# A change to a kernel

A Trainium2 kernel in raw Bass for eight cores. Each change is traced through the code before it is run; then its result is given, and at the end why.

## The inputs

From the reference program:

~~~python
kernel_name = 'mk_dlrm_tower_d1_rec_r8_51d1a9'
~~~

The reference program's inputs, by name, type and shape, before any split over the cores:

~~~text
dense_ctx: float32 [512, 16]
ids: int32 [512, 8]
tbl_0: float32 [1250, 1024]
tbl_1: float32 [1250, 1024]
tbl_2: float32 [1250, 1024]
tbl_3: float32 [1250, 1024]
tbl_4: float32 [12500, 1024]
tbl_5: float32 [1250, 1024]
tbl_6: float32 [1250, 1024]
tbl_7: float32 [1250, 1024]
W_top1: float32 [1040, 512]
b_top1: float32 [512]
W_top2: float32 [512, 256]
b_top2: float32 [256]
W_top3: float32 [256, 1]
L0_rec_Wn1: float32 [1024, 1024]
L0_rec_bn1: float32 [1024]
L0_rec_Wn2: float32 [1024, 1024]
L0_rec_bn2: float32 [1024]
L0_rec_Wa1: float32 [2048, 1024]
L0_rec_ba1: float32 [1024]
L0_rec_Wa2: float32 [1024, 1024]
L0_rec_ba2: float32 [1024]
L0_rec_Wo1: float32 [2048, 1024]
L0_rec_bo1: float32 [1024]
L0_rec_Wo2: float32 [1024, 1024]
L0_rec_bo2: float32 [1024]
L0_rec_not_idx: int32 [2]
L0_rec_and_pairs: int32 [2, 2]
L0_rec_or_pairs: int32 [1, 2]
~~~

## The kernel

This version passes the check below. Parts that the changes do not touch are left out, as marked.

~~~python
from contextlib import ExitStack
import concourse.bass as bass
from concourse import mybir
ALU = mybir.AluOpType
ACT = mybir.ActivationFunctionType
AX = mybir.AxisListType
F32 = mybir.dt.float32
F32R = mybir.dt.float32r
I32 = mybir.dt.int32
CORES = 8
P = 128
R = 512 // CORES
H = 1024
KT = H // P
KH = KT // 2
NF = 8
NPAIR = 6
NG = NF // 2
NE = NF + 2
D1, D2, DC = 512, 256, 16
BANK = 512
SQ = 32
HALVES = ((0, KH), (KH, KH))
QUARTERS = ((0, KH), (KT, KH), (KH, KH), (KT + KH, KH))
def by_rows(layer, parts):
    return [(layer, k, n, c, BANK) for k, n in parts for c in (0, BANK)]
UNITS = (by_rows("n1", HALVES) + by_rows("n2", HALVES) + by_rows("a1", QUARTERS) + by_rows("o1", QUARTERS)
# ... lines 28 to 33 left out
N_UNIT = len(UNITS)
FIRST = {name: [v[0] for v in UNITS].index(name) for name in ("n1", "n2", "a1", "o1", "a2", "o2", "t1", "t2")}
U_N1, U_N2, U_A1, U_O1, U_A2, U_O2, U_T1, U_T2 = FIRST.values()
SPLIT = [u for u in range(N_UNIT) if UNITS[u][0] not in ("t1", "t2")]
U_Z = (U_O2 + 2, U_O2 + 4, SPLIT[-1])
Z_PARTS = ((0, 4), (4, 2), (6, 2))
UNIT = KHUNIT = KH * BANK
RAW_RING = 9
HI_RING = 4
TOP_AT = 20
def split_no(u):
    return SPLIT.index(u)
def unit_columns(u):
    return UNITS[u][2] * UNITS[u][4]
B_N1, B_N2, B_A1, B_O1, B_A2, B_O2 = range(6)
SEL_N1, SEL_N2, SEL_A1, SEL_O1, SEL_Z = range(5)
N_SEL = 5
EXTRA_ROWS = 6
LO_AT = 32
EK = LO_AT + EXTRA_ROWS
X_W = H
X_TIMES = X_W
X_COLS = X_TIMES + 2 * N_SEL
TOP_K = DC + 1
T_1, T_2, T_IN = 0, D1, D1 + D2
T_COLS = T_IN + R
I_IDS = 0
I_OFFS = I_IDS + NG
I_FIELD = I_OFFS + NG
I_MINE = I_FIELD + NF
I_COLS = I_MINE + 1
C_IDENT, C_SUM = 0, P
C_FIELD_NO = C_SUM + R
C_SECOND = C_FIELD_NO + NF
C_W3 = C_SECOND + 1
C_COLS = C_W3 + D2 // P
WARM_UP = 36
def program(nc, table, ints, consts, extras, top, stream, out):
    V = table.shape[0]
    with ExitStack() as ctx:
        used = [(nc.sbuf_base + 63) // 64 * 64]
        def place(name, shape, dt, at=None):
            size = 4
            for n in shape[1:]:
                size *= n
            if at is None:
                at = used[0]
                used[0] += (size + 31) // 32 * 32
            return nc.alloc_sbuf_tensor_at(name, shape, dt, offset=at)
        def area(size):
            at = used[0]
            used[0] += size
            return at
# ... lines 87 to 96 left out
        rest = e_rows[0]
        or1 = place("or1", [P, 2, KT, 2, R], F32R)
        entries = place("entries", [P, KT, NE, R], F32)
        rows_a = place("rows_a", [P, H], F32)
        rows_b = place("rows_b", [P, H], F32, at_rows[2])
        t_rows = place("t_rows", [P, H], F32)
        at_st = area(3 * KT * 2 * R * 4)
        and2 = place("and2", [P, KT, 2, R], F32R, at_st)
        or2 = place("or2", [P, KT, 2, R], F32R, at_st + KT * 2 * R * 4)
        z = place("z", [P, KT, R], F32, at_st + 2 * KT * 2 * R * 4)
        extras_raw = place("extras_raw", [EK, X_COLS], F32, at_st)
        top_sb = place("top_sb", [TOP_K, T_COLS], F32)
        h1 = place("h1", [P, D1 // P, R], F32)
        h2 = place("h2", [P, D2 // P, R], F32)
        ex = place("ex", [EK, X_W], F32R)
        sel = place("sel", [EK, N_SEL, P], F32R)
        con = place("con", [P, C_COLS], F32)
        y_row = place("y_row", [1, R], F32)
        ints_i = place("ints_i", [P, I_COLS], I32)
        ints_f = place("ints_f", [P, I_COLS], F32)
        e_idx = place("e_idx", [P, NG], I32)
        slot_n0 = place("slot_n0", [P, NPAIR], F32)
        slot_n1 = place("slot_n1", [P, NPAIR], F32)
# ... lines 120 to 135 left out
        w_rest = place("w_rest", [P, NG], F32)
# ... lines 137 to 143 left out
        nc.sbuf_tensor("fence", [P, used[0] - nc.sbuf_base], mybir.dt.uint8).__enter__()
        acc = [ctx.enter_context(nc.psum_tensor(f"acc{i}", [P, H], F32)) for i in range(2)]
        tps = [ctx.enter_context(nc.psum_tensor(f"tps{i}", [P, KT, P], F32)) for i in range(2)]
        def halved(h):
            return slice(h * KH, (h + 1) * KH)
        sums = [[t[:, h * KH:h * KH + KH // 2, :].rearrange("p k (j b) -> p (k j) b", j=2) for h in range(2)] for t in tps]
        h1_ps = [acc[1][:, (f // 2) * BANK + f % 2 * R:(f // 2) * BANK + f % 2 * R + R] for f in range(D1 // P)]
        z_ps = [acc[0][:, 0:BANK], acc[0][:, BANK:BANK + BANK // 2], tps[0][:, KH:KH + 2, :].rearrange("p k c -> p (k c)")]
        z_tps = [tps[0][:, 0:2, :].rearrange("p k (j b) -> p (k j) b", j=2), tps[1][:, 0, :].rearrange("p (k b) -> p k b", k=2),
                 tps[0][:, 2, :].rearrange("p (k b) -> p k b", k=2)]
        h2_ps = [tps[1][:, KH, f * R:f * R + R] for f in range(D2 // P)]
        y_ps = tps[1][0:1, 1, 0:R]
        ident = con[:, C_IDENT:C_IDENT + P]
        half_sum = con[:, C_SUM:C_SUM + R]
        field_no = con[:, C_FIELD_NO:C_FIELD_NO + NF]
        pair_fields = ints_f[:, I_FIELD + 2:I_FIELD + NF]
        n0, n1 = ints_f[:, I_FIELD:I_FIELD + 1], ints_f[:, I_FIELD + 1:I_FIELD + 2]
        def sem(name):
            return ctx.enter_context(nc.semaphore(name))
        ints_in, consts_in, top_in = sem("ints_in"), sem("consts_in"), sem("top_in")
        extras_zero, extras_in = sem("extras_zero"), sem("extras_in")
        raw_in = [sem(f"raw_in{i}") for i in range(RAW_RING)]
        hi_set, lo_set, unit_used = sem("hi_set"), sem("lo_set"), sem("unit_used")
        extras_hi, extras_lo = sem("extras_hi"), sem("extras_lo")
        prep, idx_set, entry_set = sem("prep"), sem("idx_set"), sem("entry_set")
        rows_in = [sem(f"rows_in{g}") for g in range(NG)]
        rest_weights, rest_added = sem("rest_weights"), sem("rest_added")
        emb_tp, emb_set = sem("emb_tp"), [sem("emb_set0"), sem("emb_set1")]
        x_hi, x_lo = sem("x_hi"), sem("x_lo")
        n1_rows, hid_tp, hid_hi, hid_lo = sem("n1_rows"), sem("hid_tp"), sem("hid_hi"), sem("hid_lo")
        n2_rows, t_tp, t_set = sem("n2_rows"), sem("t_tp"), [sem("t_set0"), sem("t_set1")]
        slot_hi, slot_lo = sem("slot_hi"), sem("slot_lo")
        a1_rows, and_tp, and_hi, and_lo = sem("a1_rows"), sem("and_tp"), sem("and_hi"), sem("and_lo")
        o1_rows, or_tp, or_hi, or_lo = sem("o1_rows"), sem("or_tp"), sem("or_hi"), sem("or_lo")
        z_rows, z_tp, z_set = sem("z_rows"), sem("z_tp"), sem("z_set")
        h1_done, h1_set, h2_done, h2_set = sem("h1_done"), sem("h1_set"), sem("h2_done"), sem("h2_set")
        y_done, y_set, stored = sem("y_done"), sem("y_set"), sem("stored")
        HI, LO = 0, 1
        block = ctx.enter_context(nc.Block())
        @block.sync
        def _(sp):
            sp.dma_start(ints_i[:], ints).then_inc(ints_in, 16)
            at = 0
            for u in range(N_UNIT):
                n = unit_columns(u)
                if u in (1, 2):
                    sp.wait_ge(rows_in[u - 1], 16)
                if u >= RAW_RING:
                    sp.wait_ge(unit_used, u - RAW_RING + 1)
                sp.dma_start(w_raw[:, u % RAW_RING, 0:n],
                             stream[at:at + P * n].rearrange("(p c) -> p c", p=P)).then_inc(raw_in[u % RAW_RING], 16)
                at += P * n
                if u == TOP_AT:
                    sp.dma_start(top_sb[:], top).then_inc(top_in, 16)
            sp.wait_ge(stored, 16)
        @block.gpsimd
        def _(pool):
            pool.memset(extras_raw[0:LO_AT, :], 0.0).then_inc(extras_zero, 1)
            pool.wait_ge(idx_set, 1)
            for g in range(NG):
                pool.indirect_dma_start(e_rows[g][:], None, table, bass.IndirectOffsetOnAxis(ap=e_idx[:, g:g + 1], axis=0),
                                        bounds_check=V - 1, oob_is_err=False).then_inc(rows_in[g], 16)
        @block.tensor
        def _(pe):
            def bank(a, b):
                return acc[a][:, b * BANK:(b + 1) * BANK]
            def part_of(x, part, k0):
                return lambda i: x[:, part, k0 + i, :]
            def both_of(x, k0):
                return lambda i: x[:, k0 + i].rearrange("p j b -> p (j b)")
            def hi_pass(u, dst, x_of, stop=False):
                pe.wait_ge(hi_set, split_no(u) + 1)
                _, _, tiles, _, n = UNITS[u]
                for i in range(tiles):
                    ins = pe.matmul(dst, x_of(i), w_hi[:, split_no(u) % HI_RING, i * n:(i + 1) * n], start=False, stop=stop and i == tiles - 1)
                return ins
            def lo_pass(u, dst, x_of, stop=False):
                pe.wait_ge(lo_set, split_no(u) + 1)
                _, _, tiles, _, n = UNITS[u]
                for i in range(tiles):
                    ins = pe.matmul(dst, x_of(i), w_lo[:, u % RAW_RING, i * n:(i + 1) * n], start=False, stop=stop and i == tiles - 1)
                return ins
            def bias(dst, n, b, kind, start=True):
                pe.matmul(dst, sel[:, kind, :], ex[:, b * BANK:b * BANK + n], start=start, stop=False)
            def transposes(tp, rows, h, done):
                for k in range(h * KH, (h + 1) * KH):
                    ins = pe.transpose(tp[:, k, :], rows[:, k * P:(k + 1) * P], ident)
                ins.then_inc(done, 1)
            def summed_transposes(dst, rows, done):
                for k in range(KH):
                    ins = pe.matmul(dst[:, k, :], rows[:, k * P:(k + 1) * P], half_sum, start=True, stop=True)
                ins.then_inc(done, 1)
            def busy(n):
                for _ in range(n):
                    pe.transpose(tps[1][:, KT - 1, :], ident, ident)
            pe.wait_ge(consts_in, 16)
            busy(WARM_UP)
            for g in range(NG):
                pe.wait_ge(rows_in[g], 16)
                for h in range(2):
                    if g >= 2:
                        pe.wait_ge(emb_set[h], g - 1)
                    transposes(tps[g % 2], e_rows[g], h, emb_tp)
            pe.wait_ge(extras_lo, 1)
            for b in range(2):
                bias(bank(0, b), BANK, b, SEL_N1)
                bias(bank(1, b), BANK, b, SEL_N2)
            for i in range(4):
# ... lines 252 to 258 left out
                pe.wait_ge(x_lo, 2 * h + 2)
                hi_pass(u, bank(0, b), part_of(x, LO, h * KH), h == 1).then_inc(unit_used, 1)
            for i in range(4):
                u, h, b = U_N2 + i, i // 2, i % 2
# ... lines 263 to 273 left out
                pe.wait_ge(hid_lo, h + 1)
                hi_pass(u, bank(1, b), part_of(hid, LO, h * KH), h == 1).then_inc(unit_used, 1)
            for i in range(8):
                u, q, b = U_A1 + i, i // 2, i % 2
# ... lines 278 to 284 left out
                pe.wait_ge(slot_lo, 2 * q + 2)
                hi_pass(u, bank(0, b), part_of(xs, LO, k0), q == 3).then_inc(unit_used, 1)
            for b in range(2):
                bias(bank(1, b), BANK, b, SEL_O1)
            for i in range(8):
                u, q, b = U_O1 + i, i // 2, i % 2
                pe.wait_ge(slot_hi, 9 + q % 2)
                pe.wait_ge(slot_lo, 9 + q % 2)
                xs = both_of(or1[:, q % 2], q // 2 * KH)
                hi_pass(u, bank(1, b), xs)
                lo_pass(u, bank(1, b), xs, q == 3).then_inc(unit_used, 1)
                if i in (1, 2):
                    pe.wait_ge(a1_rows, i)
                    summed_transposes(sums[0][i - 1], rows_a[:, (i - 1) * BANK:i * BANK], and_tp)
            pe.matmul(z_ps[0], sel[:, SEL_Z, :], ex[:, 0:BANK], start=True, stop=False)
            pe.matmul(z_ps[1], sel[:, SEL_Z, :], ex[:, BANK:BANK + BANK // 2], start=True, stop=False)
            pe.wait_ge(and_lo, 2)
            pe.matmul(z_ps[2], sel[:, SEL_Z, :], ex[:, BANK + BANK // 2:H], start=True, stop=False)
            for i in range(4):
                u, h, b = U_A2 + i, i // 2, i % 2
                pe.wait_ge(and_hi, h + 1)
                pe.wait_ge(and_lo, h + 1)
                xs = both_of(and2, h * KH)
                if b == 0:
                    hi_pass(u, z_ps[0], xs)
                    lo_pass(u, z_ps[0], xs).then_inc(unit_used, 1)
                else:
                    pe.wait_ge(hi_set, split_no(u) + 1)
                    for k in range(KH):
                        for c in range(2):
                            at = k * BANK + c * BANK // 2
                            pe.matmul(z_ps[1 + c], xs(k), w_hi[:, split_no(u) % HI_RING, at:at + BANK // 2], start=False, stop=False)
                    pe.wait_ge(lo_set, split_no(u) + 1)
                    for k in range(KH):
                        for c in range(2):
                            at = k * BANK + c * BANK // 2
                            ins = pe.matmul(z_ps[1 + c], xs(k), w_lo[:, u % RAW_RING, at:at + BANK // 2], start=False, stop=False)
                    ins.then_inc(unit_used, 1)
                if i in (1, 2):
                    pe.wait_ge(o1_rows, i)
                    summed_transposes(sums[1][i - 1], rows_b[:, (i - 1) * BANK:i * BANK], or_tp)
            pe.wait_ge(top_in, 16)
            for f in range(D1 // P):
                pe.matmul(h1_ps[f], top_sb[:, T_1 + f * P:T_1 + (f + 1) * P], top_sb[:, T_IN:T_IN + R], start=f % 2 == 0, stop=False)
            def o2_unit(u):
                _, k0, tiles, c0, n = UNITS[u]
                pe.wait_ge(or_hi, k0 // KH + 1)
                pe.wait_ge(or_lo, k0 // KH + 1)
                part = 0 if c0 < BANK else 1 if c0 == BANK else 2
                hi_pass(u, z_ps[part], both_of(or2, k0))
                lo_pass(u, z_ps[part], both_of(or2, k0), u in U_Z).then_inc(unit_used, 1)
            def t1_unit(u):
                _, k0, tiles, _, _ = UNITS[u]
                pe.wait_ge(raw_in[u % RAW_RING], 16 * (u // RAW_RING + 1))
                for k in range(k0, k0 + tiles):
                    for f in range(D1 // P):
                        at = (k - k0) * D1 + f * P
                        ins = pe.matmul(h1_ps[f], w_raw[:, u % RAW_RING, at:at + P], z[:, k, :], start=False, stop=k == KT - 1 and f % 2 == 1)
                        if k == KT - 1 and f == 1:
                            ins.then_inc(h1_done, 1)
                return ins
            def z_transposes(part):
                k0, tiles = Z_PARTS[part]
                pe.wait_ge(z_rows, part + 1)
                for k in range(tiles):
                    ins = pe.matmul(z_tps[part][:, k, :], rows_a[:, (k0 + k) * P:(k0 + k + 1) * P], half_sum, start=True, stop=True)
                ins.then_inc(z_tp, 1)
# ... lines 352 to 369 left out
            for u in (U_T2, U_T2 + 1):
                pe.wait_ge(raw_in[u % RAW_RING], 16 * (u // RAW_RING + 1))
                pe.wait_ge(h1_set, u - U_T2 + 1)
                for i in range(2):
                    for f in range(D2 // P):
                        ins = pe.matmul(h2_ps[f], w_raw[:, u % RAW_RING, i * D2 + f * P:i * D2 + (f + 1) * P], h1[:, 2 * (u - U_T2) + i, :],
                                        start=False, stop=u == N_UNIT - 1 and i == 1 and f == D2 // P - 1)
            ins.then_inc(h2_done, 1)
            pe.wait_ge(h2_set, 1)
            for f in range(D2 // P):
                ins = pe.matmul(y_ps, con[:, C_W3 + f:C_W3 + f + 1], h2[:, f, :], start=f == 0, stop=f == D2 // P - 1)
            ins.then_inc(y_done, 1)
        @block.scalar
        def _(act):
            act.dma_start(con[:], consts).then_inc(consts_in, 16)
            act.dma_start(extras_raw[LO_AT:EK, :], extras).then_inc(extras_in, 16)
            act.wait_ge(extras_zero, 1)
            act.dma_start(extras_raw[0:EXTRA_ROWS, :], extras).then_inc(extras_in, 16)
            def weights_hi(u):
                act.wait_ge(raw_in[u % RAW_RING], 16 * (u // RAW_RING + 1))
                if split_no(u) >= HI_RING:
                    act.wait_ge(unit_used, SPLIT[split_no(u) - HI_RING] + 1)
                n = unit_columns(u)
                act.copy(w_hi[:, split_no(u) % HI_RING, 0:n], w_raw[:, u % RAW_RING, 0:n]).then_inc(hi_set, 1)
            def read_out(rows, a, b, func, after, ready):
                cols = slice(b * BANK, (b + 1) * BANK)
                act.wait_ge(unit_used, after)
                act.activation(rows[:, cols], acc[a][:, cols], func).then_inc(ready, 1)
            def entry_hi(dst, entry, tiles, ready):
                act.copy(dst, entries[:, tiles, bass.ds(entry, 1), :]).then_inc(ready, 1)
            def halves_of(x):
                return x[:, HI].rearrange("p k (j b) -> p k j b", j=2)
            act.wait_ge(extras_in, 32)
            act.copy(ex[:], extras_raw[:, 0:X_W])
            act.copy(sel[:].rearrange("p s (j b) -> p (s j) b", j=2),
                     extras_raw[:, X_TIMES:X_COLS].unsqueeze(2).broadcast_to([EK, 2 * N_SEL, R])).then_inc(extras_hi, 1)
            weights_hi(0)
            act.wait_ge(ints_in, 16)
            field = [act.value_load(ints_i[0:1, I_FIELD + j:I_FIELD + j + 1], min_val=0, max_val=NF - 1) for j in range(2)]
            act.wait_ge(entry_set, 1)
            slot = [act.value_load(slot_entry[0:1, s:s + 1], min_val=0, max_val=NE - 1) for s in range(NPAIR)]
            for g in range(NG):
                act.wait_ge(emb_tp, 2 * g + 1)
                act.copy(entries[:, halved(0), 2 * g:2 * g + 2, :].rearrange("p k j b -> p k (j b)"),
                         tps[g % 2][:, halved(0), :]).then_inc(emb_set[0], 1)
            for h in range(2):
                act.wait_ge(emb_set[h], NG)
                for j in range(2):
                    entry_hi(halves_of(x)[:, halved(h), j:j + 1, :], field[j], halved(h), x_hi)
                weights_hi(1 + h)
            act.wait_ge(emb_tp, 2)
            act.wait_ge(rest_weights, 1)
            act.activation(rest[:], rest[:], ACT.Copy, scale=w_rest[:, 0:1]).then_inc(rest_added, 1)
            weights_hi(3)
            weights_hi(4)
            read_out(rows_a, 0, 0, ACT.Relu, U_N1 + 3, n1_rows)
            weights_hi(5)
            act.wait_ge(hid_tp, 1)
            act.copy(hid[:, HI, halved(0), :], tps[0][:, halved(0), :]).then_inc(hid_hi, 1)
            read_out(rows_a, 0, 1, ACT.Relu, U_N1 + 4, n1_rows)
            weights_hi(6)
            weights_hi(7)
            act.wait_ge(hid_tp, 2)
            act.copy(hid[:, HI, halved(1), :], tps[0][:, halved(1), :]).then_inc(hid_hi, 1)
            weights_hi(8)
            weights_hi(9)
            read_out(t_rows, 1, 0, ACT.Tanh, U_N2 + 3, n2_rows)
            weights_hi(10)
            act.wait_ge(t_tp, 1)
            act.copy(entries[:, halved(0), NF:NE, :].rearrange("p k j b -> p k (j b)"), tps[1][:, halved(0), :]).then_inc(t_set[0], 1)
            act.wait_ge(t_set[0], 1)
            for j in range(2):
                entry_hi(halves_of(and1[0])[:, halved(0), j:j + 1, :], slot[2 * j], halved(0), slot_hi)
# ... lines 443 to 445 left out
            weights_hi(11)
            act.wait_ge(t_set[1], 1)
            for g in range(2):
                for j in range(2):
                    entry_hi(halves_of(and1[g])[:, halved(1), j:j + 1, :], slot[2 * j + g], halved(1), slot_hi)
                weights_hi(12 + g)
            for j in range(2):
                entry_hi(or1[:, j, :, HI:HI + 1, :], slot[4 + j], slice(0, KT), slot_hi)
                weights_hi(14 + j)
            weights_hi(16)
            weights_hi(17)
            for b in range(2):
                read_out(rows_a, 0, b, ACT.Relu, U_A1 + 7 + b, a1_rows)
                weights_hi(18 + b)
            for h in range(2):
                act.wait_ge(and_tp, h + 1)
                act.copy(and2[:, halved(h), HI, :], sums[0][h]).then_inc(and_hi, 1)
                weights_hi(20 + h)
            for u in range(22, U_A2 + 2):
                weights_hi(u)
            for b in range(2):
                if b == 0:
                    act.wait_ge(rest_added, NG)
                read_out(rows_b, 1, b, ACT.Copy, U_O1 + 7 + b, o1_rows)
                weights_hi(U_A2 + 2 + b)
            for h in range(2):
                act.wait_ge(or_tp, h + 1)
                act.activation(or2[:, halved(h), HI, :], sums[1][h], ACT.Relu).then_inc(or_hi, 1)
                weights_hi(U_O2 + h)
            for u in range(U_O2 + 2, U_T1):
                weights_hi(u)
            def z_copy(part):
                k0, tiles = Z_PARTS[part]
                act.wait_ge(z_tp, part + 1)
                act.copy(z[:, k0:k0 + tiles, :], z_tps[part]).then_inc(z_set, 1)
            z_copy(0)
            for u in range(U_T1 + 2, U_Z[2] + 1):
                weights_hi(u)
            z_copy(1)
            z_copy(2)
            for h in range(2):
                act.wait_ge(h1_done, h + 1)
                act.activation(h1[:, 2 * h:2 * h + 2, :], acc[1][:, h * BANK:h * BANK + 2 * R].rearrange("p (f b) -> p f b", f=2),
                               ACT.Relu).then_inc(h1_set, 1)
            act.wait_ge(h2_done, 1)
            act.activation(h2[:], tps[1][:, KH, :].rearrange("p (f b) -> p f b", f=2), ACT.Relu).then_inc(h2_set, 1)
            act.wait_ge(y_done, 1)
            act.copy(y_row[:], y_ps).then_inc(y_set, 1)
            act.wait_ge(y_set, 1)
            act.dma_start(out.rearrange("b o -> o b"), y_row[:]).then_inc(stored, 16)
        @block.vector
        def _(dve):
            links = [0]
            def link(ins):
                links[0] += 1
                ins.then_inc(prep, 1)
                dve.wait_ge(prep, links[0])
            def weights_lo(u):
                dve.wait_ge(hi_set, split_no(u) + 1)
                n = unit_columns(u)
                dve.tensor_tensor(w_lo[:, u % RAW_RING, 0:n], w_raw[:, u % RAW_RING, 0:n], w_hi[:, split_no(u) % HI_RING, 0:n].bitcast(F32),
                                  ALU.subtract).then_inc(lo_set, 1)
            def entry_lo(dst, hi, entry, tiles, ready):
                dve.tensor_tensor(dst, entries[:, tiles, bass.ds(entry, 1), :], hi.bitcast(F32), ALU.subtract).then_inc(ready, 1)
            def halves_of(x, part):
                return x[:, part].rearrange("p k (j b) -> p k j b", j=2)
            def add_rest(n):
                dve.wait_ge(rest_added, n)
                if n < NG:
                    dve.wait_ge(rows_in[n], 16)
                else:
                    dve.wait_ge(n2_rows, 2)
                rows, w = (e_rows[n], w_rest[:, n:n + 1]) if n < NG else (t_rows, w_t)
                dve.scalar_tensor_tensor(out=rest[:], in0=rows[:], scalar=w[:, 0:1], in1=rest[:],
                                         op0=ALU.mult, op1=ALU.add).then_inc(rest_added, 1)
            dve.wait_ge(ints_in, 16)
            dve.tensor_tensor(e_idx[:], ints_i[:, I_IDS:I_IDS + NG], ints_i[:, I_OFFS:I_OFFS + NG], ALU.add).then_inc(idx_set, 1)
            link(dve.tensor_copy(ints_f[:], ints_i[:]))
            dve.tensor_scalar(slot_n0[:], pair_fields, n0, None, ALU.is_equal)
# ... lines 525 to 550 left out
            by_pair = alone[:].rearrange("p (g j) -> p g j", j=2)
            dve.tensor_tensor(w_t[:], t_sum[:], t_once[:], ALU.mult)
            dve.tensor_copy(w_rest[0:R, :], by_pair[0:R, :, 0])
            dve.tensor_copy(w_rest[R:P, :], by_pair[R:P, :, 1]).then_inc(rest_weights, 1)
            dve.wait_ge(rest_weights, 1)
            field = [dve.value_load(ints_i[0:1, I_FIELD + j:I_FIELD + j + 1], min_val=0, max_val=NF - 1) for j in range(2)]
            dve.wait_ge(entry_set, 1)
            slot = [dve.value_load(slot_entry[0:1, s:s + 1], min_val=0, max_val=NE - 1) for s in range(NPAIR)]
            dve.wait_ge(extras_hi, 1)
            dve.tensor_tensor(ex[LO_AT:EK, :], extras_raw[LO_AT:EK, 0:X_W], ex[LO_AT:EK, :].bitcast(F32),
                              ALU.subtract).then_inc(extras_lo, 1)
            weights_lo(0)
            for g in range(NG):
                dve.wait_ge(emb_tp, 2 * g + 2)
                dve.tensor_copy(entries[:, halved(1), 2 * g:2 * g + 2, :].rearrange("p k j b -> p k (j b)"),
                                tps[g % 2][:, halved(1), :]).then_inc(emb_set[1], 1)
            for h in range(2):
                dve.wait_ge(emb_set[h], NG)
                for j in range(2):
                    dve.wait_ge(x_hi, 2 * h + j + 1)
                    entry_lo(halves_of(x, LO)[:, halved(h), j:j + 1, :], halves_of(x, HI)[:, halved(h), j:j + 1, :],
                             field[j], halved(h), x_lo)
                weights_lo(1 + h)
            weights_lo(3)
            add_rest(1)
            weights_lo(4)
            add_rest(2)
            weights_lo(5)
            dve.wait_ge(hid_hi, 1)
            dve.tensor_tensor(hid[:, LO, halved(0), :], tps[0][:, halved(0), :], hid[:, HI, halved(0), :].bitcast(F32),
                              ALU.subtract).then_inc(hid_lo, 1)
            weights_lo(6)
            add_rest(3)
            weights_lo(7)
            dve.wait_ge(hid_hi, 2)
            dve.tensor_tensor(hid[:, LO, halved(1), :], tps[0][:, halved(1), :], hid[:, HI, halved(1), :].bitcast(F32),
                              ALU.subtract).then_inc(hid_lo, 1)
            weights_lo(8)
            weights_lo(9)
            weights_lo(10)
            def and_lo_part(g, h):
                for j in range(2):
                    dve.wait_ge(slot_hi, 4 * h + 2 * g + j + 1)
                    entry_lo(halves_of(and1[g], LO)[:, halved(h), j:j + 1, :], halves_of(and1[g], HI)[:, halved(h), j:j + 1, :],
                             slot[2 * j + g], halved(h), slot_lo)
            and_lo_part(0, 0)
            and_lo_part(1, 0)
            dve.wait_ge(t_tp, 2)
            dve.tensor_copy(entries[:, halved(1), NF:NE, :].rearrange("p k j b -> p k (j b)"), tps[1][:, halved(1), :]).then_inc(t_set[1], 1)
            dve.wait_ge(t_set[1], 1)
            weights_lo(11)
            for g in range(2):
                and_lo_part(g, 1)
                weights_lo(12 + g)
            for j in range(2):
                dve.wait_ge(slot_hi, 9 + j)
                entry_lo(or1[:, j, :, LO:LO + 1, :], or1[:, j, :, HI:HI + 1, :], slot[4 + j], slice(0, KT), slot_lo)
                weights_lo(14 + j)
            for u in range(16, 20):
                weights_lo(u)
            for h in range(2):
                dve.wait_ge(and_hi, h + 1)
                dve.tensor_tensor(and2[:, halved(h), LO, :], sums[0][h], and2[:, halved(h), HI, :].bitcast(F32),
                                  ALU.subtract).then_inc(and_lo, 1)
                weights_lo(20 + h)
            weights_lo(22)
            add_rest(NG)
            for u in range(23, U_A2 + 4):
                weights_lo(u)
            for h in range(2):
                dve.wait_ge(or_hi, h + 1)
                dve.scalar_tensor_tensor(out=or2[:, halved(h), LO, :], in0=sums[1][h], scalar=0.0,
                                         in1=or2[:, halved(h), HI, :].bitcast(F32), op0=ALU.max, op1=ALU.subtract).then_inc(or_lo, 1)
                weights_lo(U_O2 + h)
            weights_lo(U_O2 + 2)
            weights_lo(U_O2 + 3)
            def z_read_out(part):
                k0, tiles = Z_PARTS[part]
                cols = slice(k0 * P, (k0 + tiles) * P)
                dve.wait_ge(unit_used, U_Z[part] + 1)
                dve.scalar_tensor_tensor(out=rows_a[:, cols], in0=z_ps[part], scalar=inv_count[:, 0:1], in1=rest[:, cols],
                                         op0=ALU.mult, op1=ALU.add).then_inc(z_rows, 1)
            dve.wait_ge(rest_added, NG + 1)
            z_read_out(0)
            weights_lo(U_O2 + 4)
# ... lines 636 to 639 left out
def kernel(**inputs):
# ... lines 641 to 644 left out
    tables = [a[f"tbl_{f}"] for f in range(NF)]
    offsets = np.cumsum([0] + [t.shape[0] for t in tables[:-1]])
    rec = {n: a["L0_rec_" + n] for n in ("Wn1", "bn1", "Wn2", "bn2", "Wa1", "ba1", "Wa2", "ba2", "Wo1", "bo1", "Wo2", "bo2")}
    fields = np.concatenate([a["L0_rec_not_idx"], a["L0_rec_and_pairs"].reshape(-1), a["L0_rec_or_pairs"].reshape(-1)])
    def by_place(v):
        return np.concatenate([v[:, 0::2], v[:, 1::2]], axis=0)
    second = np.repeat(np.arange(2), R)[:, None]
    consts = np.concatenate([np.eye(P), np.tile(np.eye(R), (2, 1)), np.tile(np.arange(NF), (P, 1)), second,
                             a["W_top3"].reshape(-1, P).T], axis=1).astype(np.float32)
    times = np.zeros((EXTRA_ROWS, N_SEL, 2), np.float32)
    for kind, row in ((SEL_N1, B_N1), (SEL_N2, B_N2), (SEL_A1, B_A1)):
        times[row, kind, :] = 1
    for kind, row, n in ((SEL_O1, B_O1, 1), (SEL_Z, B_A2, 2), (SEL_Z, B_O2, 1)):
        times[row, kind, 0] = n
    biases = np.zeros((EXTRA_ROWS, H), np.float32)
    for row, b in ((B_N1, rec["bn1"]), (B_N2, rec["bn2"]), (B_A1, rec["ba1"]), (B_O1, rec["bo1"]), (B_A2, rec["ba2"]),
                   (B_O2, rec["bo2"])):
        biases[row] = b
    top = np.zeros((TOP_K, T_IN), np.float32)
    top[:DC, T_1:T_1 + D1], top[DC, T_1:T_1 + D1], top[DC, T_2:T_2 + D2] = a["W_top1"][H:], a["b_top1"], a["b_top2"]
    weights = {"n1": rec["Wn1"], "n2": rec["Wn2"], "a1": rec["Wa1"], "o1": rec["Wo1"], "a2": rec["Wa2"], "o2": rec["Wo2"],
               "t1": a["W_top1"][:H], "t2": a["W_top2"]}
    parts = [weights[name][k * P:(k + n) * P, c:c + m].reshape(n, P, m).transpose(1, 0, 2).reshape(-1) for name, k, n, c, m in UNITS]
    shared = {
        "table": np.concatenate(tables), "consts": consts, "stream": np.concatenate(parts),
        "extras": np.concatenate([biases, times.reshape(EXTRA_ROWS, -1)], axis=1),
    }
    in_maps = []
    for c in range(CORES):
        rows = slice(c * R, (c + 1) * R)
        ids = a["ids"][rows]
        in_maps.append({
            **shared,
            "ints": np.concatenate([by_place(ids), by_place(np.tile(offsets, (R, 1))), np.tile(fields, (P, 1)),
                                    np.repeat(fields[:2], R)[:, None]], axis=1).astype(ids.dtype),
            "top": np.concatenate([top, np.concatenate([a["dense_ctx"][rows].T, np.ones((1, R), np.float32)])], axis=1),
        })
    nc = bacc.Bacc("TRN2", target_bir_lowering=False, num_devices=1)
    order = ("table", "ints", "consts", "extras", "top", "stream")
    args = [nc.dram_tensor(n, in_maps[0][n].shape, mybir.dt.from_np(in_maps[0][n].dtype), kind="ExternalInput").ap() for n in order]
    out = nc.dram_tensor("out", (R, 1), F32, kind="ExternalOutput").ap()
# ... lines 686 to 689 left out
~~~

## The check

Each version is built for the chip and then run in the instruction-level simulator with its race detector on. The run must end, and the outputs must be finite and agree with the reference within bounds. A version can fail by a data race, a semaphore race, a deadlock, NaN or inf, wrong values, a read of memory that it has not written, or a refusal by the build. The simulator fills memory that was never written with NaN and refuses most reads of bytes that still belong to an earlier tile.

## Change 1, to the kernel above

~~~diff
--- before.py
+++ after.py
@@ -48,12 +48,12 @@
 B_N1, B_N2, B_A1, B_O1, B_A2, B_O2 = range(6)
 SEL_N1, SEL_N2, SEL_A1, SEL_O1, SEL_Z = range(5)
 N_SEL = 5
-EXTRA_ROWS = 6
-LO_AT = 32
-EK = LO_AT + EXTRA_ROWS
+N_BIAS = 6
+EK = 2 * N_BIAS
 X_W = H
 X_TIMES = X_W
-X_COLS = X_TIMES + 2 * N_SEL
+X_LESS = X_TIMES + 2 * N_SEL
+X_COLS = X_LESS + 1
 TOP_K = DC + 1
 T_1, T_2, T_IN = 0, D1, D1 + D2
 T_COLS = T_IN + R
@@ -108,6 +108,7 @@
         top_sb = place("top_sb", [TOP_K, T_COLS], F32)
         h1 = place("h1", [P, D1 // P, R], F32)
         h2 = place("h2", [P, D2 // P, R], F32)
+        ex_hi = place("ex_hi", [EK, X_W], F32R)
         ex = place("ex", [EK, X_W], F32R)
         sel = place("sel", [EK, N_SEL, P], F32R)
         con = place("con", [P, C_COLS], F32)
@@ -147,12 +148,12 @@
         def halved(h):
             return slice(h * KH, (h + 1) * KH)
         sums = [[t[:, h * KH:h * KH + KH // 2, :].rearrange("p k (j b) -> p (k j) b", j=2) for h in range(2)] for t in tps]
-        h1_ps = [acc[1][:, (f // 2) * BANK + f % 2 * R:(f // 2) * BANK + f % 2 * R + R] for f in range(D1 // P)]
-        z_ps = [acc[0][:, 0:BANK], acc[0][:, BANK:BANK + BANK // 2], tps[0][:, KH:KH + 2, :].rearrange("p k c -> p (k c)")]
-        z_tps = [tps[0][:, 0:2, :].rearrange("p k (j b) -> p (k j) b", j=2), tps[1][:, 0, :].rearrange("p (k b) -> p k b", k=2),
+        h1_ps = [tps[1][:, f // 2 * KH, f % 2 * R:f % 2 * R + R] for f in range(D1 // P)]
+        z_ps = [acc[0][:, 0:BANK], acc[0][:, BANK:BANK + BANK // 2], acc[1][:, 0:BANK // 2]]
+        z_tps = [tps[0][:, 0:2, :].rearrange("p k (j b) -> p (k j) b", j=2), tps[0][:, KH, :].rearrange("p (k b) -> p k b", k=2),
                  tps[0][:, 2, :].rearrange("p (k b) -> p k b", k=2)]
-        h2_ps = [tps[1][:, KH, f * R:f * R + R] for f in range(D2 // P)]
-        y_ps = tps[1][0:1, 1, 0:R]
+        h2_ps = [acc[1][:, BANK + f * R:BANK + f * R + R] for f in range(D2 // P)]
+        y_ps = acc[1][0:1, BANK + P:BANK + P + R]
         ident = con[:, C_IDENT:C_IDENT + P]
         half_sum = con[:, C_SUM:C_SUM + R]
         field_no = con[:, C_FIELD_NO:C_FIELD_NO + NF]
@@ -161,7 +162,7 @@
         def sem(name):
             return ctx.enter_context(nc.semaphore(name))
         ints_in, consts_in, top_in = sem("ints_in"), sem("consts_in"), sem("top_in")
-        extras_zero, extras_in = sem("extras_zero"), sem("extras_in")
+        extras_in = sem("extras_in")
         raw_in = [sem(f"raw_in{i}") for i in range(RAW_RING)]
         hi_set, lo_set, unit_used = sem("hi_set"), sem("lo_set"), sem("unit_used")
         extras_hi, extras_lo = sem("extras_hi"), sem("extras_lo")
@@ -198,7 +199,6 @@
             sp.wait_ge(stored, 16)
         @block.gpsimd
         def _(pool):
-            pool.memset(extras_raw[0:LO_AT, :], 0.0).then_inc(extras_zero, 1)
             pool.wait_ge(idx_set, 1)
             for g in range(NG):
                 pool.indirect_dma_start(e_rows[g][:], None, table, bass.IndirectOffsetOnAxis(ap=e_idx[:, g:g + 1], axis=0),
@@ -296,10 +296,15 @@
                 if i in (1, 2):
                     pe.wait_ge(a1_rows, i)
                     summed_transposes(sums[0][i - 1], rows_a[:, (i - 1) * BANK:i * BANK], and_tp)
-            pe.matmul(z_ps[0], sel[:, SEL_Z, :], ex[:, 0:BANK], start=True, stop=False)
-            pe.matmul(z_ps[1], sel[:, SEL_Z, :], ex[:, BANK:BANK + BANK // 2], start=True, stop=False)
-            pe.wait_ge(and_lo, 2)
-            pe.matmul(z_ps[2], sel[:, SEL_Z, :], ex[:, BANK + BANK // 2:H], start=True, stop=False)
+                if i == 3:
+                    for c in range(2):
+                        pe.matmul(z_ps[c], sel[:, SEL_Z, :], ex[:, c * BANK:c * BANK + (BANK, BANK // 2)[c]], start=True, stop=False)
+                if i == 5:
+                    pe.wait_ge(top_in, 16)
+                    for h in range(2):
+                        pe.wait_ge(t_set[h], 1)
+                    for f in range(D1 // P):
+                        pe.matmul(h1_ps[f], top_sb[:, T_1 + f * P:T_1 + (f + 1) * P], top_sb[:, T_IN:T_IN + R], start=f % 2 == 0, stop=False)
             for i in range(4):
                 u, h, b = U_A2 + i, i // 2, i % 2
                 pe.wait_ge(and_hi, h + 1)
@@ -309,6 +314,9 @@
                     hi_pass(u, z_ps[0], xs)
                     lo_pass(u, z_ps[0], xs).then_inc(unit_used, 1)
                 else:
+                    if h == 0:
+                        pe.wait_ge(o1_rows, 1)
+                        pe.matmul(z_ps[2], sel[:, SEL_Z, :], ex[:, BANK + BANK // 2:H], start=True, stop=False)
                     pe.wait_ge(hi_set, split_no(u) + 1)
                     for k in range(KH):
                         for c in range(2):
@@ -321,11 +329,9 @@
                             ins = pe.matmul(z_ps[1 + c], xs(k), w_lo[:, u % RAW_RING, at:at + BANK // 2], start=False, stop=False)
                     ins.then_inc(unit_used, 1)
                 if i in (1, 2):
+                    pe.wait_ge(and_lo, 2)
                     pe.wait_ge(o1_rows, i)
-                    summed_transposes(sums[1][i - 1], rows_b[:, (i - 1) * BANK:i * BANK], or_tp)
-            pe.wait_ge(top_in, 16)
-            for f in range(D1 // P):
-                pe.matmul(h1_ps[f], top_sb[:, T_1 + f * P:T_1 + (f + 1) * P], top_sb[:, T_IN:T_IN + R], start=f % 2 == 0, stop=False)
+                    summed_transposes(sums[0][i - 1], rows_b[:, (i - 1) * BANK:i * BANK], or_tp)
             def o2_unit(u):
                 _, k0, tiles, c0, n = UNITS[u]
                 pe.wait_ge(or_hi, k0 // KH + 1)
@@ -382,9 +388,7 @@
         @block.scalar
         def _(act):
             act.dma_start(con[:], consts).then_inc(consts_in, 16)
-            act.dma_start(extras_raw[LO_AT:EK, :], extras).then_inc(extras_in, 16)
-            act.wait_ge(extras_zero, 1)
-            act.dma_start(extras_raw[0:EXTRA_ROWS, :], extras).then_inc(extras_in, 16)
+            act.dma_start(extras_raw[:], extras).then_inc(extras_in, 16)
             def weights_hi(u):
                 act.wait_ge(raw_in[u % RAW_RING], 16 * (u // RAW_RING + 1))
                 if split_no(u) >= HI_RING:
@@ -399,27 +403,28 @@
                 act.copy(dst, entries[:, tiles, bass.ds(entry, 1), :]).then_inc(ready, 1)
             def halves_of(x):
                 return x[:, HI].rearrange("p k (j b) -> p k j b", j=2)
-            act.wait_ge(extras_in, 32)
-            act.copy(ex[:], extras_raw[:, 0:X_W])
+            act.wait_ge(extras_in, 16)
+            act.copy(ex_hi[:], extras_raw[:, 0:X_W])
             act.copy(sel[:].rearrange("p s (j b) -> p (s j) b", j=2),
-                     extras_raw[:, X_TIMES:X_COLS].unsqueeze(2).broadcast_to([EK, 2 * N_SEL, R])).then_inc(extras_hi, 1)
+                     extras_raw[:, X_TIMES:X_LESS].unsqueeze(2).broadcast_to([EK, 2 * N_SEL, R])).then_inc(extras_hi, 1)
             weights_hi(0)
             act.wait_ge(ints_in, 16)
             field = [act.value_load(ints_i[0:1, I_FIELD + j:I_FIELD + j + 1], min_val=0, max_val=NF - 1) for j in range(2)]
             act.wait_ge(entry_set, 1)
             slot = [act.value_load(slot_entry[0:1, s:s + 1], min_val=0, max_val=NE - 1) for s in range(NPAIR)]
             for g in range(NG):
-                act.wait_ge(emb_tp, 2 * g + 1)
-                act.copy(entries[:, halved(0), 2 * g:2 * g + 2, :].rearrange("p k j b -> p k (j b)"),
-                         tps[g % 2][:, halved(0), :]).then_inc(emb_set[0], 1)
+                for h in range(2 if g < 2 else 1):
+                    act.wait_ge(emb_tp, 2 * g + h + 1)
+                    act.copy(entries[:, halved(h), 2 * g:2 * g + 2, :].rearrange("p k j b -> p k (j b)"),
+                             tps[g % 2][:, halved(h), :]).then_inc(emb_set[h], 1)
+                if g == 0:
+                    act.wait_ge(rest_weights, 1)
+                    act.activation(rest[:], rest[:], ACT.Copy, scale=w_rest[:, 0:1]).then_inc(rest_added, 1)
             for h in range(2):
                 act.wait_ge(emb_set[h], NG)
                 for j in range(2):
                     entry_hi(halves_of(x)[:, halved(h), j:j + 1, :], field[j], halved(h), x_hi)
                 weights_hi(1 + h)
-            act.wait_ge(emb_tp, 2)
-            act.wait_ge(rest_weights, 1)
-            act.activation(rest[:], rest[:], ACT.Copy, scale=w_rest[:, 0:1]).then_inc(rest_added, 1)
             weights_hi(3)
             weights_hi(4)
             read_out(rows_a, 0, 0, ACT.Relu, U_N1 + 3, n1_rows)
@@ -457,11 +462,12 @@
             for b in range(2):
                 read_out(rows_a, 0, b, ACT.Relu, U_A1 + 7 + b, a1_rows)
                 weights_hi(18 + b)
+            weights_hi(20)
             for h in range(2):
                 act.wait_ge(and_tp, h + 1)
                 act.copy(and2[:, halved(h), HI, :], sums[0][h]).then_inc(and_hi, 1)
-                weights_hi(20 + h)
-            for u in range(22, U_A2 + 2):
+                weights_hi(21 + h)
+            for u in range(23, U_A2 + 2):
                 weights_hi(u)
             for b in range(2):
                 if b == 0:
@@ -470,7 +476,7 @@
                 weights_hi(U_A2 + 2 + b)
             for h in range(2):
                 act.wait_ge(or_tp, h + 1)
-                act.activation(or2[:, halved(h), HI, :], sums[1][h], ACT.Relu).then_inc(or_hi, 1)
+                act.activation(or2[:, halved(h), HI, :], sums[0][h], ACT.Relu).then_inc(or_hi, 1)
                 weights_hi(U_O2 + h)
             for u in range(U_O2 + 2, U_T1):
                 weights_hi(u)
@@ -485,10 +491,10 @@
             z_copy(2)
             for h in range(2):
                 act.wait_ge(h1_done, h + 1)
-                act.activation(h1[:, 2 * h:2 * h + 2, :], acc[1][:, h * BANK:h * BANK + 2 * R].rearrange("p (f b) -> p f b", f=2),
+                act.activation(h1[:, 2 * h:2 * h + 2, :], tps[1][:, h * KH, :].rearrange("p (f b) -> p f b", f=2),
                                ACT.Relu).then_inc(h1_set, 1)
             act.wait_ge(h2_done, 1)
-            act.activation(h2[:], tps[1][:, KH, :].rearrange("p (f b) -> p f b", f=2), ACT.Relu).then_inc(h2_set, 1)
+            act.activation(h2[:], acc[1][:, BANK:BANK + P].rearrange("p (f b) -> p f b", f=2), ACT.Relu).then_inc(h2_set, 1)
             act.wait_ge(y_done, 1)
             act.copy(y_row[:], y_ps).then_inc(y_set, 1)
             act.wait_ge(y_set, 1)
@@ -557,13 +563,16 @@
             dve.wait_ge(entry_set, 1)
             slot = [dve.value_load(slot_entry[0:1, s:s + 1], min_val=0, max_val=NE - 1) for s in range(NPAIR)]
             dve.wait_ge(extras_hi, 1)
-            dve.tensor_tensor(ex[LO_AT:EK, :], extras_raw[LO_AT:EK, 0:X_W], ex[LO_AT:EK, :].bitcast(F32),
-                              ALU.subtract).then_inc(extras_lo, 1)
+            dve.scalar_tensor_tensor(out=ex[:], in0=ex_hi[:].bitcast(F32), scalar=extras_raw[:, X_LESS:X_LESS + 1],
+                                     in1=extras_raw[:, 0:X_W], op0=ALU.mult, op1=ALU.add).then_inc(extras_lo, 1)
             weights_lo(0)
-            for g in range(NG):
+            add_rest(1)
+            for g in range(2, NG):
                 dve.wait_ge(emb_tp, 2 * g + 2)
                 dve.tensor_copy(entries[:, halved(1), 2 * g:2 * g + 2, :].rearrange("p k j b -> p k (j b)"),
                                 tps[g % 2][:, halved(1), :]).then_inc(emb_set[1], 1)
+                if g == 2:
+                    add_rest(2)
             for h in range(2):
                 dve.wait_ge(emb_set[h], NG)
                 for j in range(2):
@@ -572,15 +581,13 @@
                              field[j], halved(h), x_lo)
                 weights_lo(1 + h)
             weights_lo(3)
-            add_rest(1)
+            add_rest(3)
             weights_lo(4)
-            add_rest(2)
             weights_lo(5)
             dve.wait_ge(hid_hi, 1)
             dve.tensor_tensor(hid[:, LO, halved(0), :], tps[0][:, halved(0), :], hid[:, HI, halved(0), :].bitcast(F32),
                               ALU.subtract).then_inc(hid_lo, 1)
             weights_lo(6)
-            add_rest(3)
             weights_lo(7)
             dve.wait_ge(hid_hi, 2)
             dve.tensor_tensor(hid[:, LO, halved(1), :], tps[0][:, halved(1), :], hid[:, HI, halved(1), :].bitcast(F32),
@@ -608,18 +615,18 @@
                 weights_lo(14 + j)
             for u in range(16, 20):
                 weights_lo(u)
+            weights_lo(20)
             for h in range(2):
                 dve.wait_ge(and_hi, h + 1)
                 dve.tensor_tensor(and2[:, halved(h), LO, :], sums[0][h], and2[:, halved(h), HI, :].bitcast(F32),
                                   ALU.subtract).then_inc(and_lo, 1)
-                weights_lo(20 + h)
-            weights_lo(22)
+                weights_lo(21 + h)
             add_rest(NG)
             for u in range(23, U_A2 + 4):
                 weights_lo(u)
             for h in range(2):
                 dve.wait_ge(or_hi, h + 1)
-                dve.scalar_tensor_tensor(out=or2[:, halved(h), LO, :], in0=sums[1][h], scalar=0.0,
+                dve.scalar_tensor_tensor(out=or2[:, halved(h), LO, :], in0=sums[0][h], scalar=0.0,
                                          in1=or2[:, halved(h), HI, :].bitcast(F32), op0=ALU.max, op1=ALU.subtract).then_inc(or_lo, 1)
                 weights_lo(U_O2 + h)
             weights_lo(U_O2 + 2)
@@ -651,12 +658,12 @@
     second = np.repeat(np.arange(2), R)[:, None]
     consts = np.concatenate([np.eye(P), np.tile(np.eye(R), (2, 1)), np.tile(np.arange(NF), (P, 1)), second,
                              a["W_top3"].reshape(-1, P).T], axis=1).astype(np.float32)
-    times = np.zeros((EXTRA_ROWS, N_SEL, 2), np.float32)
+    times = np.zeros((N_BIAS, N_SEL, 2), np.float32)
     for kind, row in ((SEL_N1, B_N1), (SEL_N2, B_N2), (SEL_A1, B_A1)):
         times[row, kind, :] = 1
     for kind, row, n in ((SEL_O1, B_O1, 1), (SEL_Z, B_A2, 2), (SEL_Z, B_O2, 1)):
         times[row, kind, 0] = n
-    biases = np.zeros((EXTRA_ROWS, H), np.float32)
+    biases = np.zeros((N_BIAS, H), np.float32)
     for row, b in ((B_N1, rec["bn1"]), (B_N2, rec["bn2"]), (B_A1, rec["ba1"]), (B_O1, rec["bo1"]), (B_A2, rec["ba2"]),
                    (B_O2, rec["bo2"])):
         biases[row] = b
@@ -667,7 +674,8 @@
     parts = [weights[name][k * P:(k + n) * P, c:c + m].reshape(n, P, m).transpose(1, 0, 2).reshape(-1) for name, k, n, c, m in UNITS]
     shared = {
         "table": np.concatenate(tables), "consts": consts, "stream": np.concatenate(parts),
-        "extras": np.concatenate([biases, times.reshape(EXTRA_ROWS, -1)], axis=1),
+        "extras": np.concatenate([np.tile(np.concatenate([biases, times.reshape(N_BIAS, -1)], axis=1), (2, 1)),
+                                  np.repeat([0, -1], N_BIAS)[:, None]], axis=1).astype(np.float32),
     }
     in_maps = []
     for c in range(CORES):
~~~

### Trace

1. Hunks, in order.
 - Constants: `EXTRA_ROWS`/`LO_AT` give way to `N_BIAS = 6`, `EK = 12`, and a new column `X_LESS`.
 - New SBUF tensor `ex_hi` [12, 1024] F32R.
 - PSUM: `h1_ps` goes to `tps[1]` (both banks), `z_ps[2]` to `acc[1]` bank 0, `z_tps[1]` to `tps[0]` bank 1, and `h2_ps` and `y_ps` to `acc[1]` bank 1.
 - `extras_zero` and the Pool memset are removed.
 - PE: z biases at O1 i==3, h1 starts at i==5, `z_ps[2]` bias at A2 i==1, and the OR sums into `sums[0]`.
 - ACT: one extras DMA with a wait of 16, a copy to `ex_hi`, both halves of the g=0,1 embedding copies, and the rest scaling after g=0. `weights_hi(20)` is advanced, and the OR, h1 and h2 reads are redirected.
 - DVE: `ex` by `scalar_tensor_tensor`, embedding copies only for g=2,3, `add_rest` moved, `weights_lo(20)` advanced, OR source changed.
 - Host: `extras` becomes [12, 1035].

2. Extras. Does each row of `ex` get its value? Host rows 0-5 carry factor 0 and rows 6-11 carry -1. The instruction computes `ex_hi * factor + raw`: rows 0-5 give raw rounded into F32R, and rows 6-11 give raw minus the high part. `sel` repeats the same selectors for both groups, so the matmul adds high plus low. Width is 1024 + 10 + 1 = 1035 = `X_COLS`. All SBUF operands start at partition 0, in one quadrant. `extras_hi` comes from the second ACT instruction; ACT is strict FIFO and the copy to `ex_hi` precedes it, as the old copy to `ex` did. The single DMA gives 16, matching `wait_ge(extras_in, 16)`. The memset and its only wait went together. No uninitialised partition between the groups remains, since 12 rows are all written.

3. Space. `ex_hi` adds 4096 bytes per partition. The placements of `w_raw`, `w_hi`, `w_lo`, `x`, `hid` and `and1` are left out, so the total cannot be formed.

4. z biases at O1 i==3. Are `acc[0]` banks 0 and 1 free? PE has executed `wait_ge(a1_rows, 1)` at i=1 and `wait_ge(a1_rows, 2)` at i=2, and those increments come from the ACT reads of the two banks. Both are free. Slices are 0:512 and 512:768, as before.

5. h1 starts at O1 i==5. The readers of the t transposes in `tps[1]` are the ACT copy (`t_set[0]`) and the DVE copy (`t_set[1]`); both are awaited. `top_sb` is issued at u=20 on SP after `unit_used >= 12`, while PE is at u=21 here if O1 begins at 16, so no cycle forms. Starts at f=0 and f=2 each clear one bank; f=1 and f=3 overwrite clear bits. OR sums and z transposes have left `tps[1]`, so the printed lines do not disturb the partials. `busy` also writes `tps[1][:, KT - 1, :]`; its only printed call is the warm-up. Lines 352 to 369 are left out and may hold another, which cannot be judged.

6. A2. With layers in printed sequence, U_A2 = 24. At i=1, `wait_ge(o1_rows, 1)` needs ACT's read of `acc[1]` bank 0 after `unit_used >= 23`. ACT has issued hi 24 and 25 by then, so PE can finish unit 24 and the wait can be met. The `z_ps[2]` start follows that read, so bank 0 is free. Both passes for `z_ps[2]` follow its start.

7. OR sums into `sums[0]`. PE waits `and_lo >= 2`; the second `and_lo` follows DVE's `wait_ge(and_hi, 2)`, so both engines have read both halves. Bank 0 is rewritten at i=1 and bank 1 at i=2, each followed by its `or_tp`. The ACT sequence is 18, 19, 20, and_hi 1, 21, and_hi 2, 22, 23 onward. DVE follows with 20, and_lo 1, 21, and_lo 2, 22, add_rest, 23. `weights_hi(20)` needs `unit_used >= 17`, which PE supplies before `and_tp` matters. Numbers are contiguous and no wait closes a cycle.

8. Tail. `z_tps[1]` in `tps[0]` bank 1 follows the last OR reads, because `o2_unit` for k0=4 waits `or_hi` and `or_lo` 2. While DVE reads `z_ps[2]` in `acc[1]` bank 0, h2 work uses bank 1. `y_ps` shares bank 1 with h2, but PE starts it after `h2_set`, when ACT has read h2. ACT reads h1 pair 0 in `tps[1]` bank 0 while pair 1 lies in bank 1. This closes in printed lines.

9. Rest chain. ACT's first `rest_added` is after `emb_tp >= 2`, so both halves of `e_rows[0]` were transposed before the in-place scaling. `add_rest(1)`, (2), (3) wait 1, 2, 3 and give 2, 3, 4. This semaphore has two incrementing engines, but each increment follows a wait on the preceding count, so its values stay tied to one order.

10. Embedding copies. Does `emb_set[1]` have the same property? Its increments are now ACT g=0, ACT g=1 (`for h in range(2 if g < 2 else 1)`), DVE g=2 and DVE g=3. PE waits `emb_set[h] >= g - 1`: count 1 at g=2 and count 2 at g=3. Count 2 must mean that ACT finished g=1, h=1, because PE then overwrites `tps[1]` k=4..7, bank 1.

11. Can DVE's g=2 increment come before ACT's g=1 increment? DVE passes `add_rest(1)`, which needs `rest_added >= 1` (ACT, just after g=0) and `rows_in[1]`. It then waits `emb_tp >= 6`. PE reaches `emb_tp` 6 after `emb_set[0] >= 1` and `emb_set[1] >= 1`, both given by ACT g=0. None of these depends on ACT's g=1 copies. Thus DVE may raise `emb_set[1]` from 1 to 2 while ACT is still at g=1.

12. Continue on that schedule. PE at g=3, h=0 waits `emb_set[0] >= 2`, which is ACT g=1, h=0. It does not cover ACT g=1, h=1, the next ACT instruction. PE then finds `emb_set[1] >= 2` from ACT g=0 plus DVE g=2 and writes `tps[1]` bank 1 while ACT may be reading g=1 values there. The wait can be met by different increments, and a PSUM conflict is its consequence. ACT also has the full [128, 1024] rest scaling between g=0 and g=1, which gives DVE time to get ahead.

13. Do later waits repair it? `emb_set[1] >= NG` needs all four increments and is sound, but it comes after g=1 is overwritten. Nothing printed orders DVE g=2 after ACT g=1.

14. Forecast: the moved banks, bias arithmetic and unit order close. The two-engine count on `emb_set[1]` does not, and it is met in the embedding phase, before everything else altered on PE. The expected first failure is a semaphore race on that wait. A report as a data race on `tps[1]` bank 1 is the nearest alternative.

Verdict before the run: it fails with a semaphore race (chance of passing: 6 in 100).

### Result

The version failed with a semaphore race.

~~~text
SemaphoreRace: PE (I-281) waits for semaphore $129 emb_set1 >= 2, which can be met by Activation (I-1019) (incremented it to 2) and also by DVE (I-1403) (incremented it to 3): on hardware the wait may pass after either.
~~~

## Trying a fix

Steps 10 to 13 found this: the PE wait `emb_set1 >= 2` counts ACT's g=1 copy (I-1019, to 2), while DVE's g=2 copy (I-1403, to 3) is unordered with it. DVE must count ACT's two increments before its first own.

~~~diff
--- before.py
+++ after.py
@@ -568,4 +568,5 @@
             weights_lo(0)
             add_rest(1)
+            dve.wait_ge(emb_set[1], 2)
             for g in range(2, NG):
                 dve.wait_ge(emb_tp, 2 * g + 2)
~~~

The increments become ACT 1, ACT 2, DVE 3, DVE 4, so DVE's come after both that PE's wait counts. ACT's g=1 copies need `emb_tp` 4, given without any DVE copy, and `rest_weights`, set earlier by DVE; no cycle forms. `rest_added` already chains by count. The remaining risk is a later fault hidden by this one: the moved PSUM banks, or left-out lines 352 to 369, such as another `busy` call. Chance of passing: 87 in 100.

The patched version passed the check.

The run confirms that `dve.wait_ge(emb_set[1], 2)` closes the reported race and that no deadlock follows; the patched version was not run on a chip. It cures the fault and gives up the overlap of DVE's g=2 copy with ACT's g=1, h=1 copy. "DVE must count" is too strong: PE could instead wait for 2 at g=2, h=1, before it raises `emb_tp` to 6.

## Why change 1 failed

The rule is that an increment which a wait did not count, and which could meet it in place of a counted one, is safe only when it is ordered after the wait, or after the increments which the wait counted. It comes from the settled behaviour of the race detector. Before the change DVE alone raised `emb_set[1]`, in g order, so each count named one copy.

A run on a chip could go wrong: PE could write `tps[1]` bank 1 while ACT reads it. The Trainium skill's PSUM page says such a pair raises `PSUM_COLLISION` and gives wrong reads. Not run on a chip.

The trace in hindsight. The forecast was right, by the right cause. Steps 10 to 12 decided it.

Step 12 is false in "which gives DVE time to get ahead". DVE's `add_rest(1)` waits for `rest_added >= 1`, which that very scaling raises, so DVE stands behind it. The race remains without this aid.

Step 8 is false in "This closes in printed lines". Every printed h2 matmul has `start=False`, and no `z_transposes` call is printed; both likely lie in lines 352 to 369.

Step 5 left open a further `busy` call, and step 6 took the unit order from the printed sequence. The patched version keeps the bank moves and the bias arithmetic and passes, so those doubts are settled for the check. The bank 1 conflict in step 12 is the same fault, and the added wait removes it.

To carry over. When part of a copy loop moves to another engine, list who increments each counting semaphore, and test whether each intermediate count a wait uses can be reached without the increment it stands for.
